# A change to a kernel

A Trainium2 kernel in Tile. Each change is traced through the code before it is run; then its result is given, and at the end why.

## The inputs

The reference program's inputs, by name, type and shape:

~~~text
x: float32 [2, 256, 64, 64]
L0_conv_gn_gamma: float32 [256]
L0_conv_gn_beta: float32 [256]
L0_conv_w_qkv: float32 [768, 256]
L0_conv_w_proj: float32 [256, 256]
L0_conv_b_proj: float32 [256]
L1_conv_W: float32 [256, 4]
L1_conv_b: float32 [256]
L2_conv_w1: float32 [64, 256]
L2_conv_bn1_g: float32 [64]
L2_conv_bn1_b: float32 [64]
L2_conv_bn1_m: float32 [64]
L2_conv_bn1_v: float32 [64]
L2_conv_woff: float32 [27, 64, 3, 3]
L2_conv_boff: float32 [27]
L2_conv_w2: float32 [64, 64, 3, 3]
L2_conv_dcn_b: float32 [64]
L2_conv_bn2_g: float32 [64]
L2_conv_bn2_b: float32 [64]
L2_conv_bn2_m: float32 [64]
L2_conv_bn2_v: float32 [64]
L2_conv_w3: float32 [256, 64]
L2_conv_bn3_g: float32 [256]
L2_conv_bn3_b: float32 [256]
L2_conv_bn3_m: float32 [256]
L2_conv_bn3_v: float32 [256]
L3_conv_gn1_g: float32 [256]
L3_conv_gn1_b: float32 [256]
L3_conv_dw1: float32 [256, 1, 7, 7]
L3_conv_pw1: float32 [18, 256, 1, 1]
L3_conv_pwb1: float32 [18]
L3_conv_w1: float32 [256, 256, 3, 3]
L3_conv_b1: float32 [256]
L3_conv_gn2_g: float32 [256]
L3_conv_gn2_b: float32 [256]
L3_conv_dw2: float32 [256, 1, 7, 7]
L3_conv_pw2: float32 [18, 256, 1, 1]
L3_conv_pwb2: float32 [18]
L3_conv_w2: float32 [256, 256, 3, 3]
L3_conv_b2: float32 [256]
~~~

## The kernel

This version passes the check below. Parts that the changes do not touch are left out, as marked.

~~~python
from collections import deque
from contextlib import ExitStack
import concourse.bass as bass
import concourse.tile as tile
from concourse import mybir
from concourse.bass_utils import run_bass_kernel_spmd
from concourse.masks import make_identity
F32 = mybir.dt.float32
BF16 = mybir.dt.bfloat16
I32 = mybir.dt.int32
AF = mybir.ActivationFunctionType
ALU = mybir.AluOpType
AX = mybir.AxisListType
PSUM = bass.MemoryType.PSUM
DRAM = bass.MemoryType.DRAM
P = 128
B, C, H, W = 2, 256, 64, 64
HW = H * W
NB = HW // 512
CM = 64
K2 = 9
EPS = 1e-5
DWK = 7
GH, GW = H + 1, W + 2
(V_GN0_G, V_GN0_B, V_BPROJ) = (0, 2, 4)
V_BNV, V_BNG, V_BNM, V_BNB = 6, 10, 14, 18
V_DCNB, V_BOFF, V_PWB = 22, 23, 24
V_GN_G, V_GN_B, V_CB = (26, 32), (28, 34), (30, 36)
V_COLS = 38
def interleave(main, side, part):
    n = 0
    for at, _ in enumerate(main):
        while n < 81 * (at + 1) / (72 * part):
            next(side, None)
            n += 1
    for _ in side:
        pass
class Net:
    def __init__(self, ctx, tc, a, out):
        self.tc, self.nc, self.a, self.out = tc, tc.nc, a, out
        nc = self.nc
        const = ctx.enter_context(tc.tile_pool(name="const", bufs=1))
        self.small = ctx.enter_context(tc.tile_pool(name="small", bufs=2))
        dram = ctx.enter_context(tc.tile_pool(name="dram", bufs=1, space=DRAM))
        self.ident = const.tile([P, P], F32, name="ident")
        make_identity(nc, self.ident)
        self.vec = const.tile([P, V_COLS], F32, name="vec")
        nc.sync.dma_start(self.vec, a["vec"])
        self.sel = const.tile([P, 32], F32, name="sel")
        nc.sync.dma_start(self.sel, a["sel"])
        self.shift = const.tile([P, DWK, 32], F32, name="shift")
        nc.sync.dma_start(self.shift, a["shift"])
        self.img2, self.img3, self.x2d = [], [], []
        self.xn_d, self.xa_d = [], []
        for b in range(B):
            self.img2.append(dram.tile([GH * GW, 2 * CM], F32, name=f"img2_{b}"))
            self.img3.append(dram.tile([GH * GW, 2 * C], F32, name=f"img3_{b}"))
            self.x2d.append(dram.tile([C, HW], F32, name=f"x2d_{b}"))
            self.xn_d.append(dram.tile([C, HW], F32, name=f"xn_{b}"))
            self.xa_d.append(dram.tile([C, HW], F32, name=f"xa_{b}"))
        self.share_d = [dram.tile([16, P], F32, name=f"share_d{n}") for n in range(2)]
        vec = self.vec
        self.bn_s = const.tile([P, 4], F32, name="bn_s")
        self.bn_t = const.tile([P, 4], F32, name="bn_t")
        rstd = self.rsqrt(vec[:, V_BNV : V_BNV + 4], 4)
        nc.vector.tensor_mul(self.bn_s, rstd, vec[:, V_BNG : V_BNG + 4])
        m = self.small.tile([P, 4], F32, name="bn_m")
        nc.vector.tensor_copy(m, vec[:, V_BNM : V_BNM + 4])
        nc.vector.tensor_sub(m[:, 1:2], m[:, 1:2], vec[:, V_DCNB : V_DCNB + 1])
        nc.vector.tensor_mul(m, m, self.bn_s)
        nc.vector.tensor_sub(self.bn_t, vec[:, V_BNB : V_BNB + 4], m)
    def zero_borders(self, zero):
        nc = self.nc
        for imgs, ch in ((self.img2, CM), (self.img3, C)):
            for img in imgs:
                v = img.rearrange("(y x) (s c) -> y x s c", x=GW, c=ch)
                nc.sync.dma_start(v[0, 1 : W + 1, 0, :], zero[:W, :ch])
                nc.sync.dma_start(v[GH - 1, 1 : W + 1, 1, :], zero[:W, :ch])
                flat = img.rearrange("(y x) f -> y x f", x=GW)
                nc.sync.dma_start(flat[:, 0, :], zero[:GH, : 2 * ch])
                nc.sync.dma_start(flat[:, GW - 1, :], zero[:GH, : 2 * ch])
    def rsqrt(self, v, n):
        nc = self.nc
        ve = self.small.tile([P, n], F32, name="rs_v")
        nc.vector.tensor_scalar_add(ve, v, EPS)
        s = self.small.tile([P, n], F32, name="rs_s")
        nc.scalar.activation(s, ve, AF.Sqrt)
        r = self.small.tile([P, n], F32, name="rs_r")
        nc.vector.reciprocal(r, s)
        t = self.small.tile([P, n], F32, name="rs_t")
# ... lines 91 to 95 left out
    def norm_stats(self):
        return self.small.tile([P, 2, NB, self.nc.vector.BN_STATS_DIM], F32, name="gn_stats")
    def norm_scale(self, stats, mask, g_col, b_col, ps):
        nc, small, vec = self.nc, self.small, self.vec
        mv = small.tile([P, 2, nc.vector.BN_AGGR_DIM], F32, name="gn_mv")
        for cb in range(2):
            nc.vector.bn_aggr(mv[:, cb, :], stats[:, cb].rearrange("p i s -> p (i s)"))
        mean = small.tile([P, 2], F32, name="gn_mean")
        pm = ps([P, 2])
        nc.tensor.matmul(pm, lhsT=mask, rhs=mv[:, :, 0], start=True, stop=True)
        nc.vector.tensor_copy(mean, pm)
        e = small.tile([P, 2], F32, name="gn_e")
# ... lines 108 to 110 left out
        pv = ps([P, 2])
        nc.tensor.matmul(pv, lhsT=mask, rhs=e, start=True, stop=True)
        rstd = self.rsqrt(pv, 2)
        sc = small.tile([P, 2], F32, name="gn_sc")
        nc.vector.tensor_mul(sc, rstd, vec[:, g_col : g_col + 2])
        sh = small.tile([P, 2], F32, name="gn_sh")
# ... lines 117 to 136 left out
    def attention(self, bott):
        tc, nc, a = self.tc, self.nc, self.a
        with ExitStack() as ctx:
            wp = ctx.enter_context(tc.tile_pool(name="att_w", bufs=1))
            work = ctx.enter_context(tc.tile_pool(name="att_work", bufs=2))
            one = ctx.enter_context(tc.tile_pool(name="att_one", bufs=1))
            xp = ctx.enter_context(tc.tile_pool(name="att_x", bufs=4))
            qp = ctx.enter_context(tc.tile_pool(name="att_q", bufs=2))
            kp = ctx.enter_context(tc.tile_pool(name="att_k", bufs=5))
            vp = ctx.enter_context(tc.tile_pool(name="att_v", bufs=6))
            ep = ctx.enter_context(tc.tile_pool(name="att_e", bufs=4))
            etp = ctx.enter_context(tc.tile_pool(name="att_et", bufs=2))
            bt = bott.pools(ctx)
            psc = ctx.enter_context(tc.tile_pool(name="att_sc", bufs=2, space=PSUM))
            ptp = ctx.enter_context(tc.tile_pool(name="att_tt", bufs=2, space=PSUM))
            pav = ctx.enter_context(tc.tile_pool(name="att_av", bufs=1, space=PSUM))
            pms = ctx.enter_context(tc.tile_pool(name="att_pm", bufs=1, space=PSUM))
# ... lines 154 to 159 left out
            def ps(shape):
                return pms.tile(shape, F32, name="pm")
            def rows(t):
                return t.rearrange("(cb p) n -> p cb n", p=P)
            def block(src, i, pool=xp, name="xb"):
                t = pool.tile([P, 2, 512], F32, name=name)
                nc.sync.dma_start(t, rows(src)[:, :, 512 * i : 512 * i + 512])
                return t
            first = [block(a["x"][0], i) for i in range(4)]
            wqkv = wp.tile([P, 2, 3 * C], F32, name="wqkv")
            nc.sync.dma_start(wqkv, a["wqkv"])
            gmask = wp.tile([P, P], F32, name="gmask")
            nc.sync.dma_start(gmask, a["gmask"][:, 0, :])
            wproj = wp.tile([P, 2, C], F32, name="wproj")
            nc.sync.dma_start(wproj, a["wproj"])
            wpos = wp.tile([5, C], F32, name="wpos")
            nc.sync.dma_start(wpos, a["wpos"])
            zero = ep.tile([P, 2, 512], F32, name="e")
            nc.gpsimd.memset(zero, 0.0)
            self.zero_borders(zero.rearrange("p u n -> p (u n)"))
            halves = [slice(0, 64), slice(64, 128)]
            units = [(b, hp) for b in range(B) for hp in range(2)]
            q, k, v = {}, {}, {}
            def stats_of(b, blocks):
                stats = self.norm_stats()
                for i, t in enumerate(blocks):
                    for cb in range(2):
                        nc.vector.bn_stats(stats[:, cb, i, :], t[:, cb, :])
                    yield
                yield self.norm_scale(stats, gmask, V_GN0_G, V_GN0_B, ps)
            def normalize(b, i, coef):
                t = block(a["x"][b], i)
                for cb in range(2):
                    nc.scalar.activation(
                        t[:, cb, :], t[:, cb, :], AF.Identity,
                        scale=coef[0][:, cb : cb + 1], bias=coef[1][:, cb : cb + 1],
                    )
                nc.sync.dma_start(rows(self.xn_d[b])[:, :, 512 * i : 512 * i + 512], t)
                return t
            def prepare(b):
                for coef in stats_of(b, (block(a["x"][b], i) for i in range(NB))):
                    yield True
                for i in range(NB):
                    normalize(b, i, coef)
                    yield True
            def make_q(u, i, x, dst):
                hp = units[u][1]
                for cb in range(2):
                    nc.tensor.matmul(
                        dst, lhsT=wqkv[:, cb, hp * P : hp * P + P], rhs=x[:, cb, :],
                        start=(cb == 0), stop=(cb == 1),
                    )
                t, s = (qp.tile([P, 512], F32, name=n) for n in ("q", "qs"))
                nc.scalar.mul(t, dst, 64**-0.5)
                for j in range(2):
                    nc.sync.dma_start(s[halves[j], :], t[halves[1 - j], :])
                q[u, i] = (t, s)
            def keys(u, h, x, dst):
                at = C + units[u][1] * P + 64 * h
                for cb in range(2):
                    for j in range(2):
                        nc.tensor.matmul(
                            dst[halves[j], :],
                            lhsT=wqkv[:, cb, at : at + 64],
                            rhs=x[j][:, cb, :],
                            start=(cb == 0),
                            stop=(cb == 1),
                        )
            def values(u, x, dst):
                at = 2 * C + units[u][1] * P
                for n in range(4):
                    for cb in range(2):
                        nc.tensor.matmul(
                            dst[:, n * P : (n + 1) * P],
                            lhsT=x[:, cb, n * P : (n + 1) * P],
                            rhs=wqkv[:, cb, at : at + P],
                            start=(cb == 0),
                            stop=(cb == 1),
                        )
            def tiles(t):
                return t.rearrange("p (t c) -> p t c", c=P)
            def begin():
# ... lines 242 to 245 left out
                for c in range(4):
# ... lines 247 to 249 left out
                    pk = psc.tile([P, 2, 512], F32, name="sc")
                    k[0].append(kp.tile([P, 2, 512], F32, name="k"))
# ... lines 252 to 254 left out
                    pv = psc.tile([P, 2, 512], F32, name="sc")
                    v[0].append(vp.tile([P, 8, P], F32, name="v"))
# ... lines 257 to 262 left out
            def due(at, f):
                own.setdefault(at, deque()).append(f)
            def plan_unit(u):
                n0 = u * per_unit
                x = {}
                def load(key, i, b):
                    x.setdefault(key, []).append(block(self.xn_d[b], i))
                b = units[u][0]
                for i in range(1, NB):
# ... lines 272 to 281 left out
                def key(c, h):
                    if h == 0:
                        k.setdefault(u + 1, []).append(kp.tile([P, 2, 512], F32, name="k"))
                    pk = ps([P, 512])
                    keys(u + 1, h, x[c], pk)
                    nc.scalar.copy(k[u + 1][c][:, h, :], pk)
                def value(c, j):
                    if j == 0:
                        v.setdefault(u + 1, []).append(vp.tile([P, 8, P], F32, name="v"))
                    pv = ps([P, 512])
                    values(u + 1, x[c][j], pv)
                    nc.scalar.copy(v[u + 1][c][:, 4 * j : 4 * j + 4, :], tiles(pv))
# ... lines 294 to 299 left out
            class Block:
                def __init__(self, u, i):
                    self.u, self.i = u, i
                    self.low = work.tile([P, 4, 4], F32, name="low")
                    self.sum = work.tile([P, 4, 4], F32, name="sum")
                    at = u * per_unit + 16 * i
                    due(at + 15, self.compare)
                    due(at + 16, self.weights)
                    due(at + 18, self.spread)
                    due(at + 22, self.combine)
                    if i % 2:
                        due(at + 19, self.fetch)
                        due(at + 27, lambda: self.project(0))
                        due(at + 28, lambda: self.project(1))
                        if units[u][1] == 1:
                            due(at + 30, self.second_layer)
                def product(self, c, av):
                    if c == 0:
                        self.o = one.tile([P, 4, 256], F32, name="o")
                    nc.vector.tensor_copy(self.o[:, c, :], av)
                def compare(self):
                    low = one.tile([P, 4], F32, name="lowest")
                    nc.vector.tensor_reduce(low, self.low, AX.X, ALU.min)
                    self.w = work.tile([P, 4, 4], F32, name="w")
                    nc.vector.tensor_tensor(
                        self.w, low.unsqueeze(2).to_broadcast([P, 4, 4]), self.low, ALU.subtract
                    )
                    nc.scalar.activation(self.w, self.w, AF.Exp)
                def weights(self):
                    w = self.w
                    nc.vector.tensor_mul(self.sum, self.sum, w)
                    total = one.tile([P, 4], F32, name="total")
                    nc.vector.tensor_reduce(total, self.sum, AX.X, ALU.add)
                    nc.vector.reciprocal(total, total)
                    self.share = work.tile([P, 2, 4, 2], F32, name="share")
# ... lines 335 to 341 left out
                def spread(self):
                    pt = ps([P, 512])[:16, :P]
                    nc.tensor.transpose(pt, self.share.rearrange("p h c t -> p (h c t)"), self.ident)
                    t = one.tile([16, P], F32, name="shares")
                    nc.vector.tensor_copy(t, pt)
                    d = self.share_d[self.i % 2]
                    nc.sync.dma_start(d, t)
                    self.f = one.tile([P, 4, 256], F32, name="f")
                    for h in range(2):
                        src = d[8 * h : 8 * h + 8].rearrange("(c t) q -> c (t q)", t=2)
                        nc.sync.dma_start(
                            self.f[halves[h]], src.unsqueeze(0).to_broadcast([64, 4, 256])
                        )
                def combine(self):
                    o = self.o
                    nc.gpsimd.tensor_mul(o, o, self.f)
                    nc.gpsimd.tensor_add(o[:, 0:2], o[:, 0:2], o[:, 2:4])
                    if self.i % 2 == 0:
                        Block.avs = one.tile([P, 512], F32, name="avs")
                    self.av = Block.avs
                    half = 256 * (self.i % 2)
                    nc.gpsimd.tensor_add(self.av[:, half : half + 256], o[:, 0], o[:, 1])
                def fetch(self):
                    b, hp = units[self.u]
                    i = self.i // 2
                    self.res = block((self.xn_d, self.xa_d)[hp][b], i, one, "res")
                    if hp == 0:
                        self.pos = one.tile([5, 2, C], F32, name="pos")
                        nc.sync.dma_start(self.pos, a["pos"][:, 2 * i : 2 * i + 2, :])
                def project(self, ob):
# ... lines 372 to 374 left out
                    pp = ps([P, 512])
                    nc.tensor.matmul(
                        pp, lhsT=wproj[:, hp, oc], rhs=self.av, start=True, stop=(hp == 1)
                    )
                    res = self.res[:, ob, :]
                    if hp == 0:
                        for n in range(2):
                            nc.tensor.matmul(
                                pp[:, n * C : (n + 1) * C],
                                lhsT=self.pos[:, n, oc],
                                rhs=wpos,
                                start=False,
                                stop=(n == 1),
                            )
                        nc.vector.scalar_tensor_tensor(
                            res, pp, self.vec[:, V_BPROJ + ob : V_BPROJ + ob + 1], res,
                            ALU.add, ALU.add,
                        )
                    else:
                        nc.vector.tensor_add(res, res, pp)
                    if ob == 1:
                        nc.sync.dma_start(
                            rows(self.xa_d[b])[:, :, 512 * i : 512 * i + 512], self.res
                        )
                def second_layer(self):
                    bott.first(units[self.u][0], self.i // 2, self.res, bt, ps)
            Block.share_d, Block.xn_d, Block.xa_d = self.share_d, self.xn_d, self.xa_d
            Block.ident, Block.vec = self.ident, self.vec
            blocks = {}
            def parts(n):
                u, r = divmod(n, per_unit)
                return u, r // 16, r % 16 // 4, r % 4 // 2, r % 2
            def scores(n):
                u, i, c, t, h = parts(n)
                if n % 16 == 0:
                    blocks[n // 16] = Block(u, i)
                s = psc.tile([P, 2, 512], F32, name="sc")
                at = 256 * (i % 2) + P * t
                for j in range(2):
                    nc.tensor.matmul(
                        s[:, j, :],
                        lhsT=q[u, i // 2][int(h != j)][halves[j], at : at + P],
                        rhs=k[u][c][halves[j], h, :],
                        start=True,
                        stop=True,
                    )
                s = s.rearrange("p j n -> p (j n)")
                low = blocks[n // 16].low[:, 2 * t + h, c : c + 1]
                nc.vector.tensor_reduce(low, s, AX.X, ALU.max, negate=True)
                return s
            def exponentials(n, s):
                u, i, c, t, h = parts(n)
                e = ep.tile([P, 2, 512], F32, name="e")
                blk, g = blocks[n // 16], 2 * t + h
                nc.scalar.activation(
                    e.rearrange("p j n -> p (j n)"), s, AF.Exp,
                    bias=blk.low[:, g, c : c + 1], accum_out=blk.sum[:, g, c : c + 1],
                )
                return e
            def turn(e):
                out = []
                for j in range(2):
                    pt = ptp.tile([P, 4, P], F32, name="tt")
                    for m in range(4):
                        nc.tensor.transpose(pt[:, m, :], e[:, j, m * P : (m + 1) * P], self.ident)
                    out.append(pt)
                return out
            def keep(n, pts):
                u, i, c, t, h = parts(n)
                if n % 4 == 0:
                    ets[n // 4] = etp.tile([P, 8, 2, 256], F32, name="et")
                for j, pt in enumerate(pts):
                    dst = ets[n // 4][:, 4 * j : 4 * j + 4, h, P * t : P * t + P]
                    if j and u < 2:
                        nc.vector.tensor_copy(dst, pt)
                    else:
                        nc.scalar.copy(dst, pt)
            def attend(n):
                j, part = divmod(n, 4)
                u, i, c, _, _ = parts(4 * j)
                if part == 0:
                    now["av"] = pav.tile([P, 256], F32, name="av")
                for m in (2 * part, 2 * part + 1):
                    for h in range(2):
                        nc.tensor.matmul(
                            now["av"][halves[h], :],
                            lhsT=v[u][c][:, m, halves[h]],
                            rhs=ets[j][:, m, h, :],
                            start=(m == 0),
                            stop=(m == 7),
                        )
                if part == 3:
                    blocks[j // 4].product(c, now["av"])
                    del ets[j]
            ets, now = {}, {}
            back = []
            def background(count):
                for g in list(back):
                    while count:
                        r = next(g, None)
                        if r is None:
                            back.remove(g)
                            break
                        if not r:
                            break
                        count -= 1
            begin()
            pts, e = {}, {}
            for n in range(2):
                e[n] = exponentials(n, scores(n))
            n = 0
            while n < last + 4 or back or any(own.values()):
                u, d = divmod(n, per_unit)
                if d == 0 and u < len(units):
                    plan_unit(u)
                    if u == 0:
                        back.append(prepare(1))
                    if u == 1:
                        back.append(bott.before(0, bt, ps))
                    if u == 2:
                        back.append(bott.conv(0, bt, ps))
                    if u == 3:
                        back.insert(0, bott.before(1, bt, ps))
                def small(at):
                    steps = own.pop(at, ())
                    for f in steps:
                        f()
                    if not steps and u > 1:
                        background(1)
                if n - 1 in pts:
                    keep(n - 1, pts.pop(n - 1))
                ahead = [(m, scores(m)) for m in (n + 2, n + 3) if m < last]
                small(n)
                for m in range(2):
                    if n < last:
                        pts[n + m] = turn(e.pop(n + m))
                    if ahead:
                        at, sc = ahead.pop(0)
                        e[at] = exponentials(at, sc)
                    if m == 0:
# ... lines 515 to 523 left out
    def corners(self, i, pt, mask, base, idx, w4, pool):
        nc = self.nc
        p = pool.tile([P, 4, K2, 2], F32, name="pos")
        off = pt[:, :, 0 : 2 * K2].rearrange("p j (k t) -> p j k t", t=2)
        nc.vector.tensor_tensor(p, off, base[:, 4 * i : 4 * i + 4], ALU.add)
        if mask:
            mk = pool.tile([P, 4, K2], F32, name="mask")
# ... lines 531 to 536 left out
        whole = pool.tile([P, 4, K2, 2], I32, name="whole")
        nc.vector.tensor_copy(whole, p)
        f = pool.tile([P, 4, K2, 2], F32, name="floor")
        nc.vector.tensor_copy(f, whole)
        g = pool.tile([P, 4, K2, 2], F32, name="above")
# ... lines 542 to 544 left out
        w = pool.tile([P, 2, 4, K2, 2], F32, name="wt")
        nc.vector.tensor_tensor(w[:, 1], p, f, ALU.subtract)
        nc.vector.tensor_scalar(w[:, 0], w[:, 1], -1.0, 1.0, ALU.mult, ALU.add)
        at = pool.tile([P, 4, K2], F32, name="at")
# ... lines 549 to 559 left out
    def offsets(self, i, srcs, wt, bias, base, idx, w4, pool, ods, pdw, ps):
        nc, half, size = self.nc, DWK // 2, DWK
        m = size * 2 * K2
        pd = pdw.tile([P, 512], F32, name="pd")
        order = [half] + [t for t in range(size) if t != half]
        n = 0
        for s, src in enumerate(srcs):
            for t in order:
                y = 8 * i + t - half
                r0, r1 = max(0, -y), min(8, H - y)
                nc.tensor.matmul(
                    pd[:m, r0 * W : r1 * W],
                    lhsT=wt(s, t),
# ... lines 573 to 579 left out
        wide = ods[i % 2]
        nc.scalar.copy(wide[:m, :, half : half + W], pd[:m].rearrange("p (r w) -> p r w", w=W))
        pz = ps([P, 512])
        sums = pz.rearrange("p (r w) -> p r w", w=W)
        for t in range(size):
            g = t % 4
            nc.tensor.matmul(
                sums[32 * g : 32 * g + 32],
                lhsT=self.shift[:m, t, :],
# ... lines 589 to 593 left out
        od = pool.tile([P, 512], F32, name="od")
        nc.scalar.activation(od, pz, AF.Identity, bias=bias)
        pt = ps([P, 4, 32])
        for j in range(4):
            nc.tensor.matmul(
                pt[:, j, :], lhsT=od[:, j * P : (j + 1) * P], rhs=self.sel, start=True, stop=True
            )
        yield
        yield from self.corners(i, pt, False, base, idx[:, i], w4[:, i], pool)
    def gather(self, dst, img, idx):
        self.nc.gpsimd.indirect_dma_start(
            out=dst,
            out_offset=None,
            in_=img,
            in_offset=bass.IndirectOffsetOnAxis(ap=idx, axis=0),
        )
    def weigh(self, dst, four, w, ch):
        nc = self.nc
        nc.scalar.mul(dst, four[:, 0:ch], w[:, 0:1])
        for c in range(1, 4):
            nc.vector.scalar_tensor_tensor(
                dst, four[:, c * ch : (c + 1) * ch], w[:, c : c + 1], dst, ALU.mult, ALU.add
            )
    def sample_conv(self, img, idx, w4, wc, pools, finish):
        nc = self.nc
        gp, sp, tp, ptp, pop = pools
        outs = {}
        def products(i, k, st):
            if k == 0:
                outs[i] = pop.tile([P, 2, 512], F32, name="out")
            for c in range(2):
                for ob in range(2):
                    nc.tensor.matmul(
                        outs[i][:, ob, :],
                        lhsT=wc[k][:, c, ob * P : ob * P + P],
                        rhs=st[:, c, :],
                        start=(k == 0 and c == 0),
                        stop=(k == K2 - 1 and c == 1),
                    )
            if k == K2 - 1:
                finish(i, outs.pop(i))
        def evacuate(pt):
            st = tp.tile([P, 2, 512], F32, name="st")
            nc.scalar.copy(st, pt)
            return st
        before = None
        for i in range(NB):
            for k in range(K2):
                sampled = []
                for j in range(4):
                    s = sp.tile([P, C], F32, name="smp")
                    four = gp.tile([P, 4 * C], F32, name="four")
                    self.gather(four, img, idx[:, i, j, k : k + 1])
                    self.weigh(s, four, w4[:, i, j, k, :], C)
                    sampled.append(s)
                if before is not None:
                    st = evacuate(before[2])
                pt = ptp.tile([P, 2, 512], F32, name="pt")
                for c in range(2):
                    for j in range(4):
                        nc.tensor.transpose(
                            pt[:, c, j * P : (j + 1) * P],
                            sampled[j][:, c * P : c * P + P],
                            self.ident,
                        )
                if before is not None:
                    products(*before[:2], st)
                before = (i, k, pt)
                yield
        products(*before[:2], evacuate(before[2]))
        yield
    class Bottleneck:
        GROUPS = [(0, 1), (2, 3), (4, 5), (6, 7), (8,)]
        AHEAD = 4
        CORNERS = 11
        def __init__(self, ctx, net):
            self.net = net
            nc, a, tc = net.nc, net.a, net.tc
            wp = ctx.enter_context(tc.tile_pool(name="bt_w", bufs=1))
            self.corner = ctx.enter_context(tc.tile_pool(name="bt_c", bufs=self.CORNERS))
            self.idx, self.w4 = {}, {}
            self.h, self.blocks, self.done = {}, [0] * B, set()
            self.w1 = wp.tile([P, 2, CM], F32, name="w1")
            nc.sync.dma_start(self.w1, a["bw1"])
            self.woff = wp.tile([CM, K2, 32], F32, name="woff")
            nc.sync.dma_start(self.woff, a["woff"])
            self.w2 = wp.tile([P, 5, CM], F32, name="w2")
            nc.sync.dma_start(
                self.w2[:, 0:4, :], a["bw2"][0:512].rearrange("(c p) o -> p c o", p=P)
            )
            nc.sync.dma_start(self.w2[0:64, 4, :], a["bw2"][512:576])
            self.w3 = wp.tile([CM, C], F32, name="w3")
            nc.sync.dma_start(self.w3, a["bw3"])
            self.base = wp.tile([P, HW // P, K2, 2], F32, name="base")
            nc.sync.dma_start(self.base, a["base"])
            self.boff = wp.tile([P, 1], F32, name="boff")
            nc.vector.memset(self.boff, 0.0)
            nc.vector.tensor_copy(self.boff[32:64], net.vec[0:32, V_BOFF : V_BOFF + 1])
            self.od = wp.tile([P, 512], F32, name="bod")
            nc.gpsimd.memset(self.od, 0.0)
        def pools(self, ctx):
            tc = self.net.tc
            return {
                n: ctx.enter_context(tc.tile_pool(name=f"bt_{n}", bufs=bufs))
                for n, bufs in (("g", 5), ("s", 8), ("t", 6), ("h", 3), ("x", 2), ("work", 1))
            }
        def block(self, pool, src, i):
            t = pool.tile([P, 2, 512], F32, name="bx")
            self.net.nc.sync.dma_start(
                t, src.rearrange("(cb p) n -> p cb n", p=P)[:, :, 512 * i : 512 * i + 512]
            )
            return t
        def first(self, b, i, x, pools, ps):
            net, nc, h = self.net, self.net.nc, self.h
            s, t = net.bn_s, net.bn_t
            def rows(i):
                if (b, i) not in h:
                    h[b, i] = pools["h"].tile([CM, 10 * W], F32, name="h")
                return h[b, i]
            pc = ps([P, 512])
            for cb in range(2):
                nc.tensor.matmul(
                    pc[:CM], lhsT=self.w1[:, cb, :], rhs=x[:, cb, :],
                    start=(cb == 0), stop=(cb == 1),
                )
            where = [(rows(i), 1, 0, 8)]
            if i > 0:
                where.append((rows(i - 1), 9, 0, 1))
            if i < NB - 1:
                where.append((rows(i + 1), 0, 7, 1))
            for dst, r, r0, n in where:
                nc.scalar.activation(
                    dst[:, r * W : (r + n) * W], pc[:CM, r0 * W : (r0 + n) * W], AF.Relu,
                    scale=s[:CM, 0:1], bias=t[:CM, 0:1],
                )
            self.blocks[b] = i + 1
        def before(self, b, pools, ps):
            net, nc = self.net, self.net.nc
            work, h = pools["work"], self.h
            img = net.img2[b].rearrange("(y x) (s c) -> y x s c", x=GW, c=CM)
            def image(i):
                pt = ps([P, 4, CM])
                for j in range(4):
                    nc.tensor.transpose(
                        pt[:, j, :], h[b, i][:, W + j * P : W + j * P + P], net.ident[:CM, :CM]
                    )
                t = work.tile([P, 4, CM], F32, name="imgt")
                nc.vector.tensor_copy(t, pt)
                for r in range(2):
                    for s in range(2):
                        y0 = 8 * i + r + 1 - s
                        dst = img[y0 : y0 + 7 : 2, 1 : W + 1, s, :].rearrange("j x c -> x j c")
                        nc.sync.dma_start(dst, t[64 * r : 64 * r + 64, :, :])
            def offsets(i):
                pd = ps([P, 512])
                src = h.pop((b, i))
                for n, t in enumerate((1, 0, 2)):
                    y = 8 * i + t - 1
                    r0, r1 = max(0, -y), min(8, H - y)
                    nc.tensor.matmul(
                        pd[:96, r0 * W : r1 * W],
                        lhsT=self.woff[:, 3 * t : 3 * t + 3, :].rearrange("p t o -> p (t o)"),
# ... lines 756 to 772 left out
                for j in range(4):
                    nc.tensor.matmul(
                        pt[:, j, :], lhsT=self.od[:96, j * P : (j + 1) * P], rhs=net.sel[:96],
                        start=True, stop=True,
                    )
                idx = self.idx[b, i] = self.corner.tile([P, 4, K2], I32, name="bidx")
                w4 = self.w4[b, i] = self.corner.tile([P, 4, K2, 4], F32, name="bw4")
                for _ in net.corners(i, pt, True, self.base, idx, w4, work):
                    yield "any"
            for i in range(NB):
# ... lines 783 to 790 left out
        def conv(self, b, pools, ps):
# ... lines 792 to 794 left out
            for i in range(NB):
                for g in range(5):
                    for j in range(4) if g < 4 else (0, 2):
                        steps.append((i, g, (j,) if g < 4 else (j, j + 1)))
            fours = {}
            def gather(n):
                if n < len(steps):
                    i, g, js = steps[n]
                    fours[n] = pools["g"].tile([P, 2, 4, CM], F32, name="bfour")
                    for m, (j, k) in enumerate((j, k) for j in js for k in self.GROUPS[g]):
                        net.gather(fours[n][:, m].rearrange("p s c -> p (s c)"), net.img2[b], self.idx[b, i][:, j, k : k + 1])
            def weigh(n):
                i, g, js = steps[n]
                four, ks = fours.pop(n), self.GROUPS[g]
                w = self.w4[b, i]
                w = w[:, js[0], ks[0] : ks[0] + 2, :] if g < 4 else w[:, js[0] : js[0] + 2, ks[0], :]
                nc.vector.tensor_tensor(
                    four, four, w.unsqueeze(3).to_broadcast([P, 2, 4, CM]), ALU.mult
                )
                return four
            def add(n, four, sampled):
                i, g, js = steps[n]
                sm = pools["s"].tile([P, 2, CM], F32, name="bsmp")
                nc.vector.tensor_reduce(sm, four.rearrange("p n c f -> p n f c"), AX.X, ALU.add)
                if g < 4:
                    sampled.append(sm.rearrange("p n f -> p (n f)"))
                else:
                    sampled.extend(sm[:, m, :] for m in range(2))
            def transpose(g, sampled):
                n = CM * len(self.GROUPS[g])
                pt = ps([P, 512])
                for j, sm in enumerate(sampled):
                    nc.tensor.transpose(pt[:n, j * P : (j + 1) * P], sm[:, :n], net.ident)
                st = pools["t"].tile([P, 512], F32, name="bst")
                nc.scalar.copy(st[:n], pt[:n])
                return st
            def second(sts):
                out = ps([P, 512])
                for g, st in enumerate(sts):
                    n = CM * len(self.GROUPS[g])
                    nc.tensor.matmul(
                        out[:CM], lhsT=self.w2[:n, g, :], rhs=st[:n], start=(g == 0), stop=(g == 4)
                    )
                h2 = pools["t"].tile([P, 512], F32, name="bst")[:CM]
                nc.scalar.activation(h2, out[:CM], AF.Relu, scale=s[:CM, 1:2], bias=t[:CM, 1:2])
                return h2
            def third(ob, h2, x):
                pc = ps([P, 512])
                nc.tensor.matmul(
                    pc, lhsT=self.w3[:, ob * P : ob * P + P], rhs=h2, start=True, stop=True
                )
                xs = x[:, ob, :]
                nc.vector.scalar_tensor_tensor(
                    xs, pc, s[:, 2 + ob : 3 + ob], xs, ALU.mult, ALU.add
                )
                nc.vector.tensor_scalar(xs, xs, t[:, 2 + ob : 3 + ob], 0.0, ALU.add, ALU.max)
            while b not in self.done:
                yield False
            for n in range(self.AHEAD):
                gather(n)
                yield "a"
            sampled, sts, last = [], [], deque()
            for n, (i, g, js) in enumerate(steps):
                gather(n + self.AHEAD)
                if g == 0 and js == (0,):
                    x = self.block(pools["x"], net.xa_d[b], i)
                four = weigh(n)
                yield "b"
                add(n, four, sampled)
                if last:
                    last.popleft()()
                yield "a"
                if js[-1] < 3:
                    continue
                last.append(lambda g=g, sm=sampled: sts.append(transpose(g, sm)))
                sampled = []
                if g == 4:
                    def finish(i=i, x=x):
                        h2 = second(sts)
                        sts.clear()
                        yield "any"
                        for ob in range(2):
                            third(ob, h2, x)
                            if ob == 1:
                                nc.sync.dma_start(
                                    net.x2d[b].rearrange("(cb p) n -> p cb n", p=P)[
                                        :, :, 512 * i : 512 * i + 512
                                    ],
                                    x,
                                )
                            yield "ba"[ob]
                    last.popleft()()
                    del self.idx[b, i]
                    yield "any"
                    yield from finish()
    def deform(self, bott):
        tc, nc, a = self.tc, self.nc, self.a
        with ExitStack() as ctx:
            wp = ctx.enter_context(tc.tile_pool(name="df_w", bufs=1))
            work = ctx.enter_context(tc.tile_pool(name="df_work", bufs=2))
            gp = ctx.enter_context(tc.tile_pool(name="df_g", bufs=9))
            sp = ctx.enter_context(tc.tile_pool(name="df_s", bufs=8))
            tp = ctx.enter_context(tc.tile_pool(name="df_t", bufs=2))
            pmisc = ctx.enter_context(tc.tile_pool(name="df_pm", bufs=1, space=PSUM))
            pdw = ctx.enter_context(tc.tile_pool(name="df_pd", bufs=1, space=PSUM))
            ptp = ctx.enter_context(tc.tile_pool(name="df_pt", bufs=2, space=PSUM))
            pop = ctx.enter_context(tc.tile_pool(name="df_po", bufs=1, space=PSUM))
            T = DWK * DWK
            def ps(shape):
                return pmisc.tile(shape, F32, name="pm")
            x = {}
            def load(b, pool):
                x[b] = pool.tile([P, 2, HW], F32, name=f"x{b}")
                src = self.x2d[b].rearrange("(cb p) n -> p cb n", p=P)
                for i in range(4):
                    cols = slice(1024 * i, 1024 * i + 1024)
                    nc.sync.dma_start(x[b][:, :, cols], src[:, :, cols])
            load(0, wp)
            ods = [wp.tile([P, 8, W + DWK - 1], F32, name=f"wide{n}") for n in range(2)]
            for t in ods:
                nc.gpsimd.memset(t, 0.0)
            gmask = wp.tile([P, P], F32, name="gmask")
            nc.sync.dma_start(gmask, a["gmask"][:, 1, :])
            base = bott.base
            idx = [wp.tile([P, NB, 4, K2], I32, name=f"didx{b}") for b in range(B)]
            w4 = [wp.tile([P, NB, 4, K2, 4], F32, name=f"dw4{b}") for b in range(B)]
            def offset_weights(l):
                dw = wp.tile([P, 2, T], F32, name="dw")
                nc.sync.dma_start(dw, a["dw"][l])
                pw = wp.tile([P, 2, 2 * K2], F32, name="pw")
                nc.sync.dma_start(pw, a["pw"][l])
                wf = wp.tile([P, 2, T, 2 * K2], F32, name="wf")
                for cb in range(2):
                    nc.vector.tensor_tensor(
                        wf[:, cb],
                        dw[:, cb].unsqueeze(2).to_broadcast([P, T, 2 * K2]),
                        pw[:, cb].unsqueeze(1).to_broadcast([P, T, 2 * K2]),
                        ALU.mult,
                    )
                return wf
            def conv_weights(l):
                src = a["dcw"][l].rearrange("(c p) o -> p c o", p=P)
                wc = []
                for k in range(K2):
                    wc.append(wp.tile([P, 2, C], F32, name=f"wc{k}"))
                    nc.sync.dma_start(wc[k], src[:, 2 * k : 2 * k + 2, :])
                return wc
            def write_image(b):
                v = self.img3[b].rearrange("(y x) (s c) -> y x s c", x=GW, c=C)
                for i in range(NB):
                    t = work.tile([P, 4, C], F32, name="imgt")
                    for g in range(2):
                        pt = ps([P, 2, C])
                        for j in range(2):
                            px = (4 * i + g * 2 + j) * P
                            for cb in range(2):
                                nc.tensor.transpose(
                                    pt[:, j, cb * P : cb * P + P],
                                    x[b][:, cb, px : px + P],
                                    self.ident,
                                )
                        nc.vector.tensor_copy(t[:, g * 2 : g * 2 + 2, :], pt)
                        yield
                    for r in range(2):
                        for s in range(2):
                            y0 = 8 * i + r + 1 - s
                            dst = v[y0 : y0 + 7 : 2, 1 : W + 1, s, :].rearrange("j x c -> x j c")
                            nc.sync.dma_start(dst, t[64 * r : 64 * r + 64, :, :])
            def before(b, l, wf):
                self.group_norm(x[b], gmask, V_GN_G[l], V_GN_B[l], AF.Relu, ps)
                yield
                yield from write_image(b)
                for i in range(NB):
                    yield from self.offsets(
                        i,
                        [x[b][:, cb, :] for cb in range(2)],
                        lambda s, row: wf[:, s, DWK * row : DWK * row + DWK, :].rearrange(
                            "p t o -> p (t o)"
                        ),
                        self.vec[:, V_PWB + l : V_PWB + l + 1],
                        base, idx[b], w4[b], work, ods, pdw, ps,
                    )
            def finish(b, l, i, out):
                cols = slice(512 * i, 512 * i + 512)
                for ob in range(2):
                    bias = self.vec[:, V_CB[l] + ob : V_CB[l] + ob + 1]
                    if l == 0:
                        nc.scalar.activation(
                            x[b][:, ob, cols], out[:, ob, :], AF.Identity, bias=bias
                        )
                    else:
                        rows = slice(ob * P, ob * P + P)
                        res = work.tile([P, 512], F32, name="res")
                        nc.sync.dma_start(res, self.x2d[b][rows, cols])
                        nc.vector.scalar_tensor_tensor(
                            res, out[:, ob, :], bias, res, ALU.add, ALU.add
                        )
                        nc.sync.dma_start(self.out[b, rows, cols], res)
            def conv(b, l, wc):
                return self.sample_conv(
                    self.img3[b], idx[b], w4[b], wc, (gp, sp, tp, ptp, pop),
                    lambda i, out: finish(b, l, i, out),
                )
            wf, wc = offset_weights(0), conv_weights(0)
            first = conv(0, 0, wc)
            with ExitStack() as inner:
                second = bott.conv(1, bott.pools(inner), ps)
                for _ in before(0, 0, wf):
                    next(second, None)
                    next(second, None)
                for n, _ in enumerate(second):
                    if n % 8 == 7:
                        next(first, None)
            load(1, ctx.enter_context(tc.tile_pool(name="df_x1", bufs=1)))
            interleave(first, before(1, 0, wf), 0.6)
            wf = offset_weights(1)
            interleave(conv(1, 0, wc), before(0, 1, wf), 0.93)
            wc = conv_weights(1)
            interleave(conv(0, 1, wc), before(1, 1, wf), 0.93)
            for _ in conv(1, 1, wc):
                pass
    def run(self):
        with ExitStack() as ctx:
            bott = self.Bottleneck(ctx, self)
            self.attention(bott)
            self.deform(bott)
def _layout(i):
    import numpy as np
    def cols(v):
        v = np.asarray(v).reshape(-1)
        n = (v.size + P - 1) // P
        out = np.zeros((n, P), v.dtype)
        out.reshape(-1)[: v.size] = v
        return out.T
    vec = ["L0_conv_gn_gamma", "L0_conv_gn_beta", "L0_conv_b_proj"]
    for s in ("v", "g", "m", "b"):
        vec += [f"L2_conv_bn{n}_{s}" for n in (1, 2, 3)]
    vec += ["L2_conv_dcn_b", "L2_conv_boff", "L3_conv_pwb1", "L3_conv_pwb2"]
    for n in (1, 2):
        vec += [f"L3_conv_gn{n}_g", f"L3_conv_gn{n}_b", f"L3_conv_b{n}"]
    def blocks(w):
        return w.reshape(2, P, -1).transpose(1, 0, 2)
    def padded(w):
        out = np.zeros((*w.shape[:-1], 32), w.dtype)
        out[..., : w.shape[-1]] = w
        return out
    def taps(w):
        return w.reshape(w.shape[0], w.shape[1], -1).transpose(2, 1, 0).reshape(-1, w.shape[0])
    arrays = {
        "x": i["x"].reshape(B, C, HW),
        "vec": np.concatenate([cols(i[n]) for n in vec], 1),
        "wqkv": blocks(i["L0_conv_w_qkv"].T),
        "wproj": blocks(i["L0_conv_w_proj"].T),
        "wpos": np.concatenate([i["L1_conv_W"].T, i["L1_conv_b"][None]], 0),
        "bw1": blocks(i["L2_conv_w1"].T),
        "woff": padded(i["L2_conv_woff"].reshape(27, CM, K2).transpose(1, 2, 0)),
        "bw2": taps(i["L2_conv_w2"]),
        "bw3": i["L2_conv_w3"].T,
# ... lines 1053 to 1058 left out
    one = np.arange(P)
# ... lines 1060 to 1062 left out
    row = one[:, None, None] - 2 * K2 * np.arange(DWK)[None, :, None]
# ... lines 1064 to 1074 left out
    at = np.arange(C)[None, :] * 16 + np.arange(16)[:, None]
# ... lines 1076 to 1080 left out
def kernel(**inputs):
# ... lines 1082 to 1085 left out
    aps = {
        n[3:]: nc.dram_tensor(n, v.shape, mybir.dt.from_np(v.dtype), kind="ExternalInput").ap()
        for n, v in arrays.items()
    }
    out = nc.dram_tensor("out", (B, C, HW), F32, kind="ExternalOutput").ap()
# ... lines 1091 to 1095 left out
~~~

## The check

Each version is built for the chip and then run in the instruction-level simulator with its race detector on. The run must end, and the outputs must be finite and agree with the reference within bounds. A version can fail by a data race, a semaphore race, a deadlock, NaN or inf, wrong values, a read of memory that it has not written, or a refusal by the build. The simulator fills memory that was never written with NaN and refuses most reads of bytes that still belong to an earlier tile. Tile gives a tile its slot at its first write; tiles of one tag take their slots in the order in which the code first writes them, while other ready work may be reordered; a deadlock over slots is found when the kernel is built. The race detector takes semaphore waits and drains, with what follows from them, as order. Queue order serves between TensorE's matmuls and transposes, except in the row-tile case below; on another engine it does not order a compute instruction's write after an earlier compute instruction's read, whatever the distance. It also counts as data races, when nothing orders them, two engines on one PSUM bank and 32-partition quadrant, reads included; two matmuls from different row tiles of one tiling mode into one bank and quadrant; and two Pool instructions in which different Q7 cores both read or both write the same 16 partitions, the cores being counted from each operand's start partition. A wait on an engine's compute instruction covers its earlier compute instructions. Most reads of SBUF or PSUM bytes last written under another tensor's name are refused, padding included.

## Change 1, to the kernel above

~~~diff
--- before.py
+++ after.py
@@ -432,12 +432,16 @@
                 )
                 return e
             def turn(e):
-                out = []
-                for j in range(2):
-                    pt = ptp.tile([P, 4, P], F32, name="tt")
-                    for m in range(4):
-                        nc.tensor.transpose(pt[:, m, :], e[:, j, m * P : (m + 1) * P], self.ident)
-                    out.append(pt)
+                out = [ptp.tile([P, 4, P], F32, name="tt") for _ in range(2)]
+                for m in range(4):
+                    for n in range(2):
+                        for j in range(2):
+                            half = halves[n ^ j]
+                            nc.tensor.transpose(
+                                out[j][:, m, half],
+                                e[half, j, m * P : (m + 1) * P],
+                                self.ident[half, half],
+                            )
                 return out
             def keep(n, pts):
                 u, i, c, t, h = parts(n)
@@ -664,7 +668,6 @@
         yield
     class Bottleneck:
         GROUPS = [(0, 1), (2, 3), (4, 5), (6, 7), (8,)]
-        AHEAD = 4
         CORNERS = 11
         def __init__(self, ctx, net):
             self.net = net
@@ -691,11 +694,12 @@
             nc.vector.tensor_copy(self.boff[32:64], net.vec[0:32, V_BOFF : V_BOFF + 1])
             self.od = wp.tile([P, 512], F32, name="bod")
             nc.gpsimd.memset(self.od, 0.0)
-        def pools(self, ctx):
+        def pools(self, ctx, gathers=5):
+            self.ahead = gathers - 1
             tc = self.net.tc
             return {
                 n: ctx.enter_context(tc.tile_pool(name=f"bt_{n}", bufs=bufs))
-                for n, bufs in (("g", 5), ("s", 8), ("t", 6), ("h", 3), ("x", 2), ("work", 1))
+                for n, bufs in (("g", gathers), ("s", 8), ("t", 6), ("h", 3), ("x", 2), ("work", 1))
             }
         def block(self, pool, src, i):
             t = pool.tile([P, 2, 512], F32, name="bx")
@@ -850,12 +854,13 @@
                 nc.vector.tensor_scalar(xs, xs, t[:, 2 + ob : 3 + ob], 0.0, ALU.add, ALU.max)
             while b not in self.done:
                 yield False
-            for n in range(self.AHEAD):
+            ahead = self.ahead
+            for n in range(ahead):
                 gather(n)
                 yield "a"
             sampled, sts, last = [], [], deque()
             for n, (i, g, js) in enumerate(steps):
-                gather(n + self.AHEAD)
+                gather(n + ahead)
                 if g == 0 and js == (0,):
                     x = self.block(pools["x"], net.xa_d[b], i)
                 four = weigh(n)
@@ -998,7 +1003,7 @@
             wf, wc = offset_weights(0), conv_weights(0)
             first = conv(0, 0, wc)
             with ExitStack() as inner:
-                second = bott.conv(1, bott.pools(inner), ps)
+                second = bott.conv(1, bott.pools(inner, 9), ps)
                 for _ in before(0, 0, wf):
                     next(second, None)
                     next(second, None)
~~~

### Trace

1. The hunks, in order.
 - `turn`: both "tt" PSUM tiles are now made first. Each 128x128 transpose becomes two, reading `e[half, j, ...]` with `self.ident[half, half]` and writing `out[j][:, m, half]`.
 - `Bottleneck`: the constant `AHEAD = 4` goes.
 - `pools`: new parameter `gathers=5`, sets `self.ahead = gathers - 1`, and sizes pool tag "bfour".
 - `conv`: `ahead = self.ahead` replaces the constant in the first loop and in `gather(n + ahead)`.
 - `deform`: calls `bott.pools(inner, 9)`.

2. Operand shapes in `turn`. `e` is [128, 2, 512], so `e[half, j, m*P:(m+1)*P]` is [64, 128], starting at partition 0 or 64. `self.ident[half, half]` is [64, 64] at the same start partition and is itself an identity. The result `in.T @ identity` is [128, 64], which matches `out[j][:, m, half]`. The Trainium skill allows row tiles to start at 0/32/64/96, so these operands are legal. `make_identity` wrote `ident` and `exponentials` wrote all of `e`, so nothing unwritten is read.

3. Values in `turn`. Entry (p, j, column m*128+c) should land at `out[j][c, m, p]`. The half with p in 0..63 writes columns 0..63, the other writes columns 64..127. For m = 0 the four trips are:
 - n=0, j=0: `half = halves[0]`, into `out[0][:, 0, 0:64]`.
 - n=0, j=1: `half = halves[1]`, into `out[1][:, 0, 64:128]`.
 - n=1, j=0: `half = halves[1]`, into `out[0][:, 0, 64:128]`.
 - n=1, j=1: `half = halves[0]`, into `out[1][:, 0, 0:64]`.
 For m = 3 the same four land in `[:, 3, ...]`. All 512 columns of both tiles are covered once, with no accumulation. Arithmetic and coverage are right.

4. Slots of "tt". `ptp` has `bufs=2`, one bank each: 4*128*4 = 2048 bytes. Before, the first writes were tile 0 then tile 1. Now the first write to `out[0]` is trip 1 and to `out[1]` is trip 2, the same order. Does tile 1's wait come too early, in the middle of tile 0's writes? The holders are the previous `turn`'s tiles, which `keep` reads: `keep(n - 1, ...)` is called before the next `turn(e.pop(n))`, and the code around the second is left out in part. Those readers run on ScalarE and VectorE and need only the earlier transposes. No printed line makes a cycle.

5. Which banks do the two row tiles write? Trip 1 contracts over partitions 0..63 and trip 3 over partitions 64..127. Both write `out[0]`, all 128 output partitions, so one 2 KiB bank and all four quadrants. Both have K = 64 and M = 128, so they belong to one tiling mode, at row tiles 0 and 64. Trips 2 and 4 do the same in `out[1]`, in the opposite order.

6. Does something order trip 1 before trip 3? The inner loop over `j` puts neighbouring instructions in different banks: trip 2, row tile 64, goes to `out[1]`. Trip 3 follows trip 2 in the same row tile, and queue order serves there. But trip 1 to trip 2 crosses row tiles, so the chain 1, 2, 3 has no ordered first link. The other chain fails likewise: trip 4 shares row tile 0 with trip 1 but comes after trip 3.
 The two outputs come from the same engine, and nothing reads `out[0]` between them, so no read-and-wait stands between. Column ranges 0:64 and 64:128 do not help, since the Trainium skill's PSUM page makes the bank and quadrant the unit and reports that two TensorE writes from different row tiles of one mode raise a collision.

7. Could the framework supply a semaphore? Two TensorE instructions get queue order only, which is enough except across row tiles; the safe form there is one PSUM tile per row tile. Here each PSUM tile takes both row tiles.
 Compare `scores`: its `halves[j]` operands also make row tiles, but `s[:, j, :]` is 512 fp32, one full bank per j, so each row tile keeps its own bank. `keys` slices output partitions with K = 128, which gives column tiles. In `second` the K = 64 product shares a bank with K = 128 ones, which is another tiling mode. The new `turn` is the printed place where two same-mode row tiles meet in one bank.
 MATMULs are stated to start and end in program order, yet row tiles run concurrently and the check does not accept queue order across them. The pair recurs at m boundaries: trip 3 of m=0 (row 64, `out[0]`) and trip 1 of m=1 (row 0, `out[0]`). The suspicion stands.

8. `ahead`. In `attention`, `bott.pools(ctx)` sets 4, the old value, and `conv(0, ...)` is drained there because the loop runs while `back` is not empty. In `deform`, the argument `bott.pools(inner, 9)` is evaluated before the generator body runs, so `ahead` is 8. At trip 0, tiles 0..7 exist and `gather(8)` takes slot 9 of 9. At trip n, `gather(n + 8)` reuses the slot of n-1, whose last reader, `add(n - 1, ...)`, was written in the trip before. At the end `if n < len(steps)` stops the gathers. `del self.idx[b, i]` happens only after all steps of i were gathered. No deadlock follows. Lines 792-794 are left out.

9. Space, in padded bytes during `inner`: `wp` 75360, `gp` 36864, `sp` 8192, `tp` 8192, `df_work` printed tags 20160, bottleneck pools 18432+4096+12288+8192 = 43008, `bt_w` 8352, `bt_c` 8096, `const` 1760, `small` printed tags 1408. The sum is 211392, against about 208 KiB. Tags in left-out lines of `corners` and `group_norm` could add to this, so the total cannot be closed; the printed lines fit.

10. Weighing. The bank sharing in `turn` is met at the first `turn` call on every schedule, since no semaphore separates the two row tiles. Space is tight but shows no overflow in the printed lines. Values, slots and `ahead` are sound. The forecast is a data race, from transposes of row tiles 0 and 64 into one "tt" bank.

Verdict before the run: it fails with a data race (chance of passing: 8 in 100).

### Result

The version failed with a data race.

~~~text
PsumBankConflict: PSUM bank conflict (core 0): PE WRITE(tt_464) and the earlier PE WRITE(tt_464) both use PSUM bank 4, partitions 0-31, and nothing orders them: the earlier instruction is PE instruction #109 and engine PE is only synchronized with PE instructions through #104. PSUM collision: two Tensor Engine matmuls from different row tiles (stationary operands at SBUF partitions 0 and 64, tiling mode 64x128) write the same PSUM bank quadrant (partitions 0-127 and 0-127) without ordering. The PE array runs different row tiles of one tiling mode concurrently; on trn2 this is NRT error 1004 (PSUM_COLLISION) at 4 or more fp32 columns per matmul and silently wrong sums at 1-2 columns.
Prior Instruction I-466 :  PE Matmult wait:S[Pool_49]>=3 out=[dt.float32@tt_464_set:[[512, 128], [1, 64]]] in=[dt.float32@ident_63_set:[[128, 64], [1, 64]], dt.float32@e_448_set:[[1024, 64], [1, 128]]] start_tensor_calc=True stop_tensor_calc=True is_transpose=True tile_size=(64, 128) tile_position=(0, 0) 
Current Instruction I-468 :  PE Matmult out=[dt.float32@tt_464_set+64:[[512, 128], [1, 64]]] in=[dt.float32@ident_63_set+8256:[[128, 64], [1, 64]], dt.float32@e_448_set+65536:[[1024, 64], [1, 128]]] start_tensor_calc=True stop_tensor_calc=True is_transpose=True tile_size=(64, 128) tile_position=(64, 0) 
~~~

## Trying a fix

Steps 5 to 7 found this fault: instruction #109 (I-466) is `turn`'s first trip, at tile_position (0, 0), and I-468 is its third, at (64, 0). Both write `tt_464`, bank 4, unordered. Each row tile needs its own PSUM tile, and `keep` must follow.

~~~diff
--- before.py
+++ after.py
@@ -433,11 +433,11 @@
                 return e
             def turn(e):
-                out = [ptp.tile([P, 4, P], F32, name="tt") for _ in range(2)]
+                out = [ptp.tile([P, 8, 64], F32, name="tt") for _ in range(2)]
                 for m in range(4):
-                    for n in range(2):
-                        for j in range(2):
-                            half = halves[n ^ j]
+                    for j in range(2):
+                        for n in range(2):
+                            half = halves[n]
                             nc.tensor.transpose(
-                                out[j][:, m, half],
+                                out[n][:, 4 * j + m, :],
                                 e[half, j, m * P : (m + 1) * P],
                                 self.ident[half, half],
@@ -449,5 +449,6 @@
                     ets[n // 4] = etp.tile([P, 8, 2, 256], F32, name="et")
                 for j, pt in enumerate(pts):
-                    dst = ets[n // 4][:, 4 * j : 4 * j + 4, h, P * t : P * t + P]
+                    at = P * t + 64 * j
+                    dst = ets[n // 4][:, :, h, at : at + 64]
                     if j and u < 2:
                         nc.vector.tensor_copy(dst, pt)
~~~

Now `out[0]` takes only row tile 0 and `out[1]` only row tile 64, eight blocks of 64 columns each: 2048 bytes, still one bank. `keep` puts them at query columns 0..63 and 64..127 of all eight key chunks, so `et` holds the old values. Slot reuse waits on those copies, and first writes keep their order. SBUF totals are unchanged, and the build already accepted them. The main risk is a later fault from nine gather slots. Chance of passing: 91 in 100.

The patched version passed the check.

The run bears out the cause and both edits together; the patched version was not run on a chip. It cures the fault: `out[n]` gives each row tile its own bank, and `keep` restores the layout without an added wait. The halved transposes and nine gather slots stay. What it gives up is the alternating `n ^ j` order, not needed once banks are separate. No other printed place needs mending.

## Why change 1 failed

The deciding rule is in the message, and the Trainium skill's PSUM page has it too: different row tiles of one tiling mode may not write one bank and quadrant unordered, and disjoint columns do not help. Before the change, the K = 128 transposes in `turn` used no row tiles, so queue order served.

A chip could be harmed if the two writes overlap in time: each transpose writes 64 fp32 columns, and the PSUM page measured the error at 4 or more (this kernel: not run on a chip).

The trace in hindsight. The forecast was right, and by the real cause; steps 5 and 6 decided it and hold. Step 4 says too narrowly that the readers of "tt" need only the earlier transposes: the copies in `keep` also write an "et" tile, whose slot (`bufs=2`) must first be freed by the matmuls of `attend`. The byte sum of step 9 recounts to 211392 against about 208 KiB; its "gn_stats" share assumes a value of `BN_STATS_DIM` that is not printed, and tags in left-out lines stayed open. The patched version keeps the 9 gather buffers and `ahead` and passes, so space and slots are settled. Steps 4 and 8 touched left-out lines, also settled by that pass.

To carry over. When a transpose or matmul is split by contraction partitions into row tiles, list the row tile, the PSUM bank and the quadrants of each instruction: two row tiles of one tiling mode need separate banks, separate 32-partition quadrants, or a wait or an explicit drain between them, even with disjoint columns and alternating issue order.
